# A change to a kernel

A Trainium2 kernel in raw Bass. Each change is traced through the code before it is run; then its result is given, and at the end why.

## The inputs

From the reference program:

~~~python
kernel_name = 'mk_adaln_d1_jaxref_r8_0d9c51'
~~~

The reference program's inputs, by name, type and shape:

~~~text
L0_attn_x: float32 [2, 1024, 256]
L0_attn_Wq: float32 [256, 256]
L0_attn_bq: float32 [256]
L0_attn_Wk: float32 [256, 256]
L0_attn_bk: float32 [256]
L0_attn_Wv: float32 [256, 256]
L0_attn_bv: float32 [256]
L0_attn_Wo: float32 [256, 256]
L0_attn_bo: float32 [256]
L0_ffn_gate_w: float32 [32, 256]
L0_ffn_w1: float32 [32, 256, 176]
L0_ffn_w2: float32 [32, 176, 256]
L0_ffn_w3: float32 [32, 256, 176]
L0_ffn_sw1: float32 [256, 352]
L0_ffn_sw2: float32 [352, 256]
L0_ffn_sw3: float32 [256, 352]
L0_c: float32 [2, 256]
L0_wmod: float32 [256, 1536]
~~~

## The kernel

This version passes the check below. Parts that the changes do not touch are left out, as marked.

~~~python
from contextlib import ExitStack
import numpy as np
import concourse.bass as bass
from concourse import mybir
F32 = mybir.dt.float32
BF16 = mybir.dt.bfloat16
U32 = mybir.dt.uint32
ALU = mybir.AluOpType
ACT = mybir.ActivationFunctionType
AX = mybir.AxisListType
P = 128
B, S, D = 2, 1024, 256
T = B * S
NT = T // P
BLK = 512
NB = T // BLK
TPB = BLK // P
H, HD = 16, 16
HG = 4
NG = H // HG
DC = D // P
E, TOPK, CAP, INTER = 32, 6, 256, 176
IB = INTER - P
SI = 2 * INTER
SM = [(0, 128), (128, 128), (256, SI - 256)]
NMOD = 6
NEG = -1.0e30
EPS = 1e-5
MIN_GATE = 0.25
Q_SCALE = float(HD) ** -0.5
VW = HD + 1
QPARTS = (0, 0, 1, 1, 0, 2)
KPARTS = (0, 1, 0, 1, 2, 0)
NPROD = len(QPARTS)
ROW_ALIBI = NPROD * HD
ROW_NMAX = ROW_ALIBI + 3
K_MAX = ROW_NMAX
K_EXP = ROW_NMAX + 2
SLOTS = E * CAP
SPT = SLOTS // P
SPE = CAP // P
RING = 4
COL_B = 2 * P
W13 = COL_B + 64 + IB
S_RING, M_RING, STACKS, VRING = 3, 2, 3, 3
UNITS = [(b, qb, g) for b in range(B) for qb in range(S // BLK) for g in range(NG)]
NU = len(UNITS)
def merge(*lists):
    at = sorted(((i + 1) / len(x), n, i) for n, x in enumerate(lists) for i in range(len(x)))
    return [lists[n][i] for _, n, i in at]
def plan():
    def maxes(u):
        return [("max", u, qt, hl, half) for qt in range(TPB) for hl in range(HG) for half in range(UNITS[u][1] + 1)]
    def exps(u):
        n, out = TPB * (UNITS[u][1] + 1), []
        for kt in range(n + 1):
            if kt < n:
                out += [("qk", u, kt, hl) for hl in range(HG)]
            if kt:
                out.append(("pv", u, kt - 1))
        return out
    def normed(tb):
        return [("ln", tb, pr) for pr in range(2)] + [("resid", tb)]
    def project(tb):
        return [("qkp", tb, s, c) for c in range(DC) for s in range(2)] + [("vp", tb, pr) for pr in range(2)]
    def close_x(tb):
        return [("ctxT", tb, 0), ("ctxT", tb, 1), ("wo", tb, 0), ("wo", tb, 1), ("ln2s", tb)]
    def close_h(tb):
        return [("ln2", tb), ("h2T", tb, 0), ("h2T", tb, 1), ("gate", tb)]
    def close_r(tb):
        return [("route", tb), ("pos", tb)]
    def shared(tb):
        return [("su", tb, m) for m in range(len(SM))] + [("sd", tb, pr) for pr in range(2)]
    items = [("stat", 0), ("mod",)] + normed(0) + project(0) + [("stk", 0), ("stk", 1)]
    items += [("stat", t) for t in range(1, NB)] + maxes(0) + [("nmax", 0)]
    for u in range(NU):
        tb, step, extra = u // NG, u % NG, []
        if u == 0:
            extra += [("row", b, k) for b in range(B) for k in range(2)] + [("wog",)]
        if step == 0 and tb:
# ... lines 81 to 87 left out
        ex = exps(u)
        if u + 1 < NU:
            cut = (len(ex) * 3) // 4
            items += merge(ex[:cut], maxes(u + 1), extra) + [("nmax", u + 1)] + ex[cut:]
        else:
            items += ex
        items.append(("ctx", u))
    s0, x, last = shared(0), close_x(NB - 1), NB - 1
    items += [("free",)] + x[:2] + s0[:1] + x[2:4] + s0[1:2] + x[4:] + s0[2:] + close_h(last) + shared(1)
    items += close_r(last) + shared(2) + shared(3)
    return items
def load_expert(sp, e, w1, w3, w2, w13_slot, w2_slot, loaded):
    w13 = w13_slot[:, 0:DC * W13].rearrange("p (c n) -> p c n", c=DC)
    for w, k in ((w1, 0), (w3, 1)):
        src = w[bass.ds(e, 1)].rearrange("e (c p) i -> p (e c) i", p=P)
        sp.dma_start(w13[:, :, P * k:P * (k + 1)], src[:, :, 0:P]).then_inc(loaded, 16)
        sp.dma_start(w13[:, :, COL_B + 64 * k:COL_B + 64 * k + IB], src[:, :, P:INTER]).then_inc(loaded, 16)
    sp.dma_start(w2_slot[:, 0, :], w2[bass.ds(e, 1), 0:P, :].rearrange("e p d -> (e p) d")).then_inc(loaded, 16)
    sp.dma_start(w2_slot[0:IB, 1, :], w2[bass.ds(e, 1), P:INTER, :].rearrange("e p d -> (e p) d")).then_inc(loaded, 16)
LOADS_PER_EXPERT = 6
def adaln_kernel(nc, x, Wq, bq, Wk, bk, Wv, bv, Wo, bo, gate_w, w1, w2, w3, sw1, sw2, sw3, c_in, wmod,
                 alibi, ones_rows, zero_row, masks, ident_in, tri_in, iota_in, tok_in, slot_init, out):
    ITEMS = plan()
    ORD, total = {}, {}
    for it in ITEMS:
        ORD[it] = total.get(it[0], 0)
        total[it[0]] = ORD[it] + 1
    VAR = {it: n for n, it in enumerate(i for i in ITEMS if i[0] in ("stat", "ln2s"))}
    READER = {"ln": "A", "qkp": "A", "vp": "D", "nmax": "A", "ctx": "D", "ctxT": "A", "wo": "D",
              "h2T": "A", "gate": "D", "pos": "D", "row": "D"}
    jobs = []
    for it in ITEMS:
        if it[0] == "mod":
            jobs += [("cT", "D"), ("gwT", "D"), ("modT", "D")]
        if it[0] in READER:
            jobs.append((it, READER[it[0]]))
    JOB = {n: j for j, (n, _) in enumerate(jobs)}
    seen, READ = {"A": 0, "D": 0}, []
    for _, r in jobs:
        seen[r] += 1
        READ.append((r, seen[r]))
    def upto(kind, accepts):
        return max(ORD[it] + 1 for it in ITEMS if it[0] == kind and accepts(it))
    def key_block(u, kt):
        return 2 * UNITS[u][0] + kt // TPB
    def diagonal(u, kt):
        j = kt - TPB * UNITS[u][1]
        return (j * P, True) if j >= 0 else (0, False)
    ctx = ExitStack()
    with ctx:
        def sb(name, shape, dt=F32):
            return ctx.enter_context(nc.sbuf_tensor(name, shape, dt))
        def sem(name):
            return ctx.enter_context(nc.semaphore(name))
        q_parts = [nc.dram_tensor(f"q_parts{i}", [3, D, S], BF16, kind="Internal").ap() for i in range(B)]
        k_parts = [nc.dram_tensor(f"k_parts{i}", [3, D, S], BF16, kind="Internal").ap() for i in range(B)]
        h2_rows = nc.dram_tensor("h2_rows", [T + CAP, D], F32, kind="Internal").ap()
        slot_table = nc.dram_tensor("slot_table", [SLOTS, 2], F32, kind="Internal").ap()
        bank = [ctx.enter_context(nc.psum_tensor(f"bank{i}", [P, 512], F32)) for i in range(8)]
# ... lines 147 to 151 left out
        iota_e = sb("iota_e", [P, E])
        tok_id = sb("tok_id", [P, NT])
# ... lines 154 to 165 left out
        ga, sb_row, cb1, gb, ga_bo = (sb(n, [P, B, D]) for n in ("ga", "sb_row", "cb1", "gb", "ga_bo"))
# ... lines 167 to 172 left out
        ctxT = sb("ctxT", [P, 2, 2 * DC * P])
        h2 = sb("h2", [P, TPB, D])
        h2T = sb("h2T", [P, DC, T])
        lg, sc_exp, score = (sb(n, [P, TPB, E]) for n in ("lg", "sc_exp", "score"))
        nlmax, esum, rsum = (sb(n, [P, TPB]) for n in ("nlmax", "esum", "rsum"))
        top = sb("top", [P, TPB, 8])
        topi = sb("topi", [P, TPB, 8], U32)
        topf = sb("topf", [P, TPB, 8])
        onehot = sb("onehot", [P, TPB, TOPK, E])
        onepos = sb("onepos", [P, TPB, TOPK, E])
        member = sb("member", [P, TPB, E], BF16)
        before = sb("before", [P, NT + 1, E], BF16)
        posk, addr, upper = (sb(n, [P, TPB, TOPK]) for n in ("posk", "addr", "upper"))
        slot_ix = sb("slot_ix", [P, NB, TPB, TOPK], U32)
        payload = sb("payload", [P, NB, TPB, TOPK, 2])
# ... lines 188 to 190 left out
        with ExitStack() as first:
            def sb1(name, shape, dt=F32):
                return first.enter_context(nc.sbuf_tensor(name, shape, dt))
# ... lines 194 to 236 left out
        job_full = sem("job_full")
        job_read = {"A": sem("job_read_act"), "D": sem("job_read_dve")}
        (set_up, c_exped, c_acted, wo_scaled, var_set, rstd_set, xhat_set, resid_set, parts_set,
         max_full, max_read, nm_set, score_full, exp_done, pv_done, ctxf_set, h2_set, nlmax_set, sexp_set,
         member_set, slots_set, su_full, sig_set, hid_set, sd_full, y_set, tabix_set, pads_set) = (sem(n) for n in (
             "set_up", "c_exped", "c_acted", "wo_scaled", "var_set", "rstd_set", "xhat_set", "resid_set", "parts_set", "max_full", "max_read", "nm_set", "score_full", "exp_done", "pv_done", "ctxf_set",
             "h2_set", "nlmax_set", "sexp_set", "member_set", "slots_set", "su_full", "sig_set", "hid_set",
             "sd_full", "y_set", "tabix_set", "pads_set"))
        e_staged, e_turned, e_xT, e_up, e_sig, e_hid, e_down, e_ob, e_gate0, e_gate = (sem(n) for n in (
            "e_staged", "e_turned", "e_xT", "e_up", "e_sig", "e_hid", "e_down", "e_ob", "e_gate0", "e_gate"))
        N_CONST = 12
        block = ctx.enter_context(nc.Block())
        def wait_read(eng, name):
            r, n = READ[JOB[name]]
            eng.wait_ge(job_read[r], n)
        def wait_full(eng, name):
            eng.wait_ge(job_full, JOB[name] + 1)
# ... lines 254 to 342 left out
            def begin(name):
                j = JOB[name]
                if j >= 2:
                    r, n = READ[j - 2]
                    pe.wait_ge(job_read[r], n)
                return job_bank[j % 2]
# ... lines 349 to 541 left out
            def turn(i, r):
                e = i * RING + r
                pe.wait_ge(e_x[r], 32 * i + 32)
                if not (isinstance(e, int) and e < 2):
                    pe.wait_ge(e_xT, e - 1)
                for c in range(DC):
                    for s in range(SPE):
                        ins = pe.transpose(bank[6 + r % 2][:, (SPE * c + s) * P:(SPE * c + s + 1) * P],
                                           xg[r][:, s, c * P:(c + 1) * P], ident[:, :])
                ins.then_inc(e_turned, 1)
# ... lines 552 to 567 left out
            def down(i, r):
                e = i * RING + r
                pe.wait_ge(e_hid, e + 1)
                if not (isinstance(e, int) and e < 2):
                    pe.wait_ge(e_ob, e - 1)
                for s in range(SPE):
                    o = bank[4 + r % 2][:, D * s:D * (s + 1)]
                    pe.matmul(o, hidA[r % 2][:, s * P:(s + 1) * P], w2_sb[r][:, 0, :], start=True, stop=False)
                    ins = pe.matmul(o, hidB[r % 2][:, s * P:(s + 1) * P], w2_sb[r][0:IB, 1, :], start=False, stop=True)
                ins.then_inc(e_down, 1)
            turn(0, 0)
            def body(i, first=False, last=False):
                for r in range(RING):
                    if not (last and r == RING - 1):
                        turn(i + (r + 1) // RING, (r + 1) % RING)
                    up(i, r)
                    if not (first and r == 0):
                        down(i if r else i - 1, (r - 1) % RING)
# ... lines 586 to 591 left out
        def _(act):
            act.wait_ge(l_c, 16)
            act.activation(c_exp_sb[:, :], c_sb[:, :], ACT.Exp, scale=-1.0).then_inc(c_exped, 1)
            for it in ITEMS:
# ... lines 596 to 626 left out
                elif kind == "qk":
# ... lines 628 to 633 left out
                    act.activation(p_t[:, m % 2, hl, q0:BLK], s_bank[ORD[it] % S_RING][:, q0:BLK],
                                   ACT.Exp).then_inc(exp_done, 1)
                elif kind == "ctxT":
                    _, tb, pr = it
                    wait_full(act, it)
                    if tb:
                        wait_full(act, ("wo", tb - 1, pr))
                    act.activation(ctxT[:, pr, :], job_bank[JOB[it] % 2][:, :], ACT.Copy).then_inc(job_read["A"], 1)
                elif kind == "h2T":
                    _, tb, pr = it
                    t0 = BLK * tb + 2 * P * pr
                    wait_full(act, it)
                    act.activation(h2T[:, :, t0:t0 + 2 * P],
                                   job_bank[JOB[it] % 2][:, :].rearrange("p (c t) -> p c t", c=DC),
                                   ACT.Copy).then_inc(job_read["A"], 1)
                elif kind == "route":
                    act.wait_ge(nlmax_set, it[1] + 1)
                    for i in range(TPB):
                        ins = act.activation(sc_exp[:, i, :], lg[:, i, :], ACT.Exp, bias=nlmax[:, i:i + 1],
                                             accum_out=esum[:, i:i + 1])
                    ins.then_inc(sexp_set, 1)
                elif kind == "su":
                    _, tb, m = it
                    n, rn = ORD[it], SM[m][1]
                    act.wait_ge(su_full, n + 1)
                    if n >= 2:
                        act.wait_ge(hid_set, n - 1)
                    act.activation(s_sig[0:rn, n % 2, :], bank[2 * (n % 2)][0:rn, :], ACT.Silu).then_inc(sig_set, 1)
            def sigs(i, r):
                e = i * RING + r
                act.wait_ge(e_up, e + 1)
                if not (isinstance(e, int) and e < 2):
                    act.wait_ge(e_hid, e - 1)
                act.activation(sigA[r % 2][:, :], bank[2 * (r % 2)][:, 0:CAP], ACT.Silu)
                act.activation(sigB[r % 2][:, :], bank[2 * (r % 2) + 1][0:IB, 0:CAP], ACT.Silu).then_inc(e_sig, 1)
            def gates(i, r):
                e = i * RING + r
                act.wait_ge(e_staged, e + 1)
                if not (isinstance(e, int) and e < 2):
                    act.wait_ge(e_gate, e - 1)
                for s in range(SPE):
                    ins = act.activation(gate_0[r % 2][:, s, :], gb[:, 0, :], ACT.Copy, scale=wt_st[r][:, 0, s:s + 1])
                ins.then_inc(e_gate0, 1)
            def body(i):
                for r in range(RING):
                    gates(i, r)
                    sigs(i, r)
# ... lines 681 to 684 left out
        def _(dve):
            chain = [0]
            def link(ins):
                chain[0] += 1
                ins.then_inc(dve_chain, 1)
                dve.wait_ge(dve_chain, chain[0])
            def split(it):
                n = ORD[it]
                wait_read(dve, it)
                v, pt = v32[:, n % 2, :], parts[:, n % 2, :, :]
                if n:
                    dve.wait_ge(parts_set, n)
                link(dve.tensor_tensor(res[:, :], v, pt[:, 0, :], ALU.subtract))
                link(dve.tensor_copy(pt[:, 1, :], res[:, :]))
                dve.tensor_tensor(pt[:, 2, :], res[:, :], pt[:, 1, :], ALU.subtract).then_inc(parts_set, 1)
            def gate_of(dst, src):
                link(dve.tensor_scalar(sign2[:, :], src, 0.0, 2.0, ALU.is_ge, ALU.mult))
                link(dve.tensor_scalar(sign[:, :], sign2[:, :], -1.0, None, ALU.add))
                link(dve.tensor_tensor(mag[:, :], src, sign[:, :], ALU.mult))
                return dve.scalar_tensor_tensor(out=dst, in0=mag[:, :], scalar=MIN_GATE, in1=sign[:, :],
                                                op0=ALU.max, op1=ALU.mult)
            def row_stats(tiles, into, n):
                if n:
                    dve.wait_ge(var_set, n)
                for i in range(TPB):
                    ins = dve.bn_stats(stats[:, i, :], x_sb[:, tiles + i, :])
                link(ins)
                for i in range(TPB):
                    ins = dve.bn_aggr(into[:, tiles + i, :], stats[:, i, :])
                ins.then_inc(var_set, 1)
            link(dve.memset(before[:, 0, :], 0.0))
            dve.wait_ge(c_exped, 1)
            link(dve.tensor_scalar(c_den[:, :], c_exp_sb[:, :], 1.0, None, ALU.add))
            link(dve.reciprocal(c_rec[:, :], c_den[:, :]))
            dve.tensor_tensor(c_act[:, :], c_sb[:, :], c_rec[:, :], ALU.mult).then_inc(c_acted, 1)
            for it in ITEMS:
                kind = it[0]
# ... lines 722 to 731 left out
                    dve.tensor_copy(cT[:, :, :], jb[:, 0:DC * B].rearrange("p (c b) -> p c b", c=DC)).then_inc(job_read["D"], 1)
# ... lines 733 to 738 left out
                    dve.tensor_scalar(ca1[:, :, :], jb[:, 1], 1.0, None, ALU.add).then_inc(job_read["D"], 1)
# ... lines 740 to 762 left out
                elif kind == "vp":
                    _, tb, pr = it
                    wait_full(dve, it)
                    if pr == 0:
                        if tb == 0:
                            dve.wait_ge(set_up, 1)
                        if tb >= VRING:
                            dve.wait_ge(pv_done, upto("pv", lambda i: key_block(i[1], i[2]) == tb - VRING))
                    for i in range(2):
                        ins = dve.tensor_tensor(v_aug[tb % VRING][:, 2 * pr + i, :, 0:HD],
# ... lines 773 to 775 left out
                elif kind == "max":
                    _, u, qt, hl, half = it
                    w = (qt + 1) * P if half == UNITS[u][1] else BLK
                    dve.wait_ge(max_full, ORD[it] + 1)
                    dve.reduce_max(rmax[:, half, qt, hl:hl + 1], m_bank[ORD[it] % M_RING][:, 0:w], AX.X).then_inc(max_read, 1)
                elif kind == "nmax":
                    u = it[1]
                    dve.wait_ge(max_read, upto("max", lambda i: i[1] == u))
                    if u:
                        wait_full(dve, ("nmax", u - 1))
                    m = rmax[:, 0]
                    if UNITS[u][1]:
                        m = rmax1[:, :, :]
                        link(dve.tensor_tensor(m, rmax[:, 0], rmax[:, 1], ALU.max))
                    link(dve.tensor_scalar(nm[:, :, 0, :], m, -1.0, None, ALU.mult))
                    dve.scalar_tensor_tensor(out=nm[:, :, 1, :], in0=m, scalar=-1.0, in1=nm[:, :, 0, :],
                                             op0=ALU.mult, op1=ALU.subtract).then_inc(nm_set, 1)
                elif kind == "ctx":
                    u = it[1]
                    b, qb, g = UNITS[u]
                    dve.wait_ge(pv_done, upto("pv", lambda i: i[1] == u))
                    if u:
                        wait_full(dve, ("ctx", u - 1))
                    dve.tensor_copy(ctx_f[:, :], pv_bank[:, :]).then_inc(ctxf_set, 1)
                    wait_full(dve, it)
                    if g == 0 and u:
                        wait_full(dve, ("ctxT", u // NG - 1, 1))
                    jb = job_bank[JOB[it] % 2][:, :].rearrange("p (t h d) -> p t h d", t=TPB, h=HG)
                    link(dve.reciprocal(ctx_r[:, :, :, :], jb[:, :, :, HD:HD + 1]))
                    dve.tensor_tensor(ctx_tok[:, :, HG * HD * g:HG * HD * (g + 1)].rearrange("p t (h d) -> p t h d", h=HG),
                                      jb[:, :, :, 0:HD], ctx_r[:, :, :, :].to_broadcast([P, TPB, HG, HD]),
                                      ALU.mult).then_inc(job_read["D"], 1)
                elif kind == "wo":
                    _, tb, pr = it
# ... lines 810 to 814 left out
                elif kind == "ln2s":
                    wait_read(dve, ("wo", it[1], 1))
                    row_stats(TPB * it[1], mv2, VAR[it])
                elif kind == "ln2":
                    tb = it[1]
                    dve.wait_ge(rstd_set, VAR[("ln2s", tb)] + 1)
                    if tb:
                        dve.wait_ge(l_h2, 16 * tb)
                        wait_full(dve, ("h2T", tb - 1, 1))
                    for i in range(TPB):
                        t = TPB * tb + i
                        ins = dve.tensor_scalar(h2[:, i, :], x_sb[:, t, :], mv2[:, t, 0:1], rstd2[:, t:t + 1],
                                                ALU.subtract, ALU.mult)
                    link(ins)
                    wait_read(dve, ("row", B - 1, 1))
                    for i in range(TPB):
                        ins = dve.tensor_tensor(h2[:, i, :], h2[:, i, :], cb1[:, tb // 2, :], ALU.mult)
                    link(ins)
                    for i in range(TPB):
                        ins = dve.tensor_tensor(h2[:, i, :], h2[:, i, :], sb_row[:, tb // 2, :], ALU.add)
                    ins.then_inc(h2_set, 1)
                elif kind == "gate":
                    wait_full(dve, it)
                    jb = job_bank[JOB[it] % 2][:, 0:TPB * E].rearrange("p (t e) -> p t e", t=TPB)
                    dve.tensor_copy(lg[:, :, :], jb).then_inc(job_read["D"], 1)
                    wait_read(dve, it)
                    dve.tensor_reduce(nlmax[:, :], lg[:, :, :], AX.X, ALU.max, negate=True).then_inc(nlmax_set, 1)
                elif kind == "route":
                    tb = it[1]
                    dve.wait_ge(sexp_set, tb + 1)
                    link(dve.reciprocal(rsum[:, :], esum[:, :]))
                    for i in range(TPB):
                        ins = dve.tensor_scalar(score[:, i, :], sc_exp[:, i, :], rsum[:, i:i + 1], None, ALU.mult)
                    link(ins)
                    for i in range(TPB):
                        ins = dve.max(top[:, i, :], score[:, i, :])
                    link(ins)
                    for i in range(TPB):
                        ins = dve.max_index(topi[:, i, :], top[:, i, :], score[:, i, :])
                    link(ins)
                    link(dve.tensor_copy(topf[:, :, :], topi[:, :, :]))
                    for i in range(TPB):
                        ins = dve.tensor_tensor(onehot[:, i, :, :],
                                                iota_e[:, :].rearrange("p (a e) -> p a e", a=1).to_broadcast([P, TOPK, E]),
                                                topf[:, i, 0:TOPK].rearrange("p (k a) -> p k a", a=1)
                                                .to_broadcast([P, TOPK, E]), ALU.is_equal)
                    link(ins)
                    if tb:
                        wait_full(dve, ("pos", tb - 1))
                    with nc.allow_low_precision(reason="counts up to one are exact"):
                        link(dve.tensor_reduce(member[:, :, :], onehot[:, :, :, :].rearrange("p t k e -> p t e k"),
                                               AX.X, ALU.add))
                    for i in range(TPB):
                        t = TPB * tb + i
                        ins = dve.tensor_tensor(before[:, t + 1, :], before[:, t, :], member[:, i, :], ALU.add)
                        if i < TPB - 1:
                            link(ins)
                    ins.then_inc(member_set, 1)
                elif kind == "pos":
                    tb = it[1]
                    wait_full(dve, it)
# ... lines 876 to 879 left out
                                                .to_broadcast([P, TOPK, E]), ALU.mult)
                    ins.then_inc(job_read["D"], 1)
                    wait_read(dve, it)
                    link(dve.tensor_reduce(posk[:, :, :], onepos[:, :, :, :], AX.X, ALU.add))
                    link(dve.tensor_scalar(upper[:, :, :], posk[:, :, :], float(P), float(1 - P * SPT), ALU.is_ge, ALU.mult))
                    link(dve.scalar_tensor_tensor(out=addr[:, :, :], in0=posk[:, :, :], scalar=float(SPT),
                                                  in1=upper[:, :, :], op0=ALU.mult, op1=ALU.add))
                    link(dve.tensor_scalar(upper[:, :, :], posk[:, :, :], float(CAP), float(2 * SLOTS), ALU.is_ge, ALU.mult))
                    link(dve.tensor_tensor(addr[:, :, :], addr[:, :, :], upper[:, :, :], ALU.add))
                    dve.scalar_tensor_tensor(out=slot_ix[:, tb, :, :], in0=topf[:, :, 0:TOPK], scalar=float(SPE),
                                             in1=addr[:, :, :], op0=ALU.mult, op1=ALU.add)
                    dve.tensor_copy(payload[:, tb, :, :, 1], top[:, :, 0:TOPK])
                    dve.tensor_copy(payload[:, tb, :, :, 0],
                                    tok_id[:, TPB * tb:TPB * (tb + 1)].rearrange("p (t a) -> p t a", a=1)
                                    .to_broadcast([P, TPB, TOPK])).then_inc(slots_set, 1)
                elif kind == "su":
                    _, tb, m = it
                    n, rn = ORD[it], SM[m][1]
                    dve.wait_ge(sig_set, n + 1)
                    if m == 0 and tb >= 2:
                        dve.wait_ge(sd_full, 2 * (tb - 1))
                    dve.tensor_tensor(s_hid[0:rn, tb % 2, m, :], s_sig[0:rn, n % 2, :], bank[2 * (n % 2) + 1][0:rn, :],
                                      ALU.mult).then_inc(hid_set, 1)
                elif kind == "sd":
                    _, tb, pr = it
                    n = ORD[it]
                    dve.wait_ge(sd_full, n + 1)
                    if n >= 2:
                        dve.wait_ge(l_y[n % 2], 16 * (n // 2))
# ... lines 909 to 923 left out
            def keep_xT(i, r):
                e = i * RING + r
                dve.wait_ge(e_turned, e + 1)
                if not (isinstance(e, int) and e < 2):
                    dve.wait_ge(e_up, e - 1)
                dve.tensor_copy(xgT[r % 2][:, :, :], bank[6 + r % 2][:, :].rearrange("p (c t) -> p c t", c=DC))\
                   .then_inc(e_xT, 1)
            def hids(i, r):
                e = i * RING + r
                dve.wait_ge(e_sig, e + 1)
                if not (isinstance(e, int) and e < 2):
                    dve.wait_ge(e_down, e - 1)
                dve.tensor_tensor(hidA[r % 2][:, :], sigA[r % 2][:, :], bank[2 * (r % 2)][:, CAP:2 * CAP], ALU.mult)
                dve.tensor_tensor(hidB[r % 2][:, :], sigB[r % 2][:, :], bank[2 * (r % 2) + 1][64:64 + IB, 0:CAP],
                                  ALU.mult).then_inc(e_hid, 1)
            def gates(i, r):
                e = i * RING + r
                dve.wait_ge(e_gate0, e + 1)
                if not (isinstance(e, int) and e < 2):
                    dve.wait_ge(e_ob, e - 1)
                for s in range(SPE):
                    ins = dve.scalar_tensor_tensor(out=gate_w_sb[r % 2][:, s, :], in0=gb[:, 1, :], scalar=wt_st[r][:, 1, s:s + 1],
                                                   in1=gate_0[r % 2][:, s, :], op0=ALU.mult, op1=ALU.add)
                ins.then_inc(e_gate, 1)
            def weigh(i, r):
                e = i * RING + r
                dve.wait_ge(e_down, e + 1)
                dve.wait_ge(e_gate, e + 1)
                if not (isinstance(e, int) and e < 2):
                    dve.wait_ge(e_added, 16 * SPE * (e - 1))
                dve.tensor_tensor(ob[r % 2][:, :, :], bank[4 + r % 2][:, :].rearrange("p (s d) -> p s d", s=SPE),
                                  gate_w_sb[r % 2][:, :, :], ALU.mult).then_inc(e_ob, 1)
            keep_xT(0, 0)
            def body(i, first=False, last=False):
                for r in range(RING):
                    if not (last and r == RING - 1):
                        keep_xT(i + (r + 1) // RING, (r + 1) % RING)
                    gates(i, r)
                    hids(i, r)
                    if not (first and r == 0):
                        weigh(i if r else i - 1, (r - 1) % RING)
# ... lines 965 to 970 left out
        def _(pool):
            chain = [0]
            def link(ins):
                chain[0] += 1
                ins.then_inc(pool_chain, 1)
                pool.wait_ge(pool_chain, chain[0])
            link(pool.memset(neg_half[:, :], -0.5))
            for v in v_aug:
                pool.memset(v[:, :, :, HD:VW], 1.0)
            pool.memset(zero_b[:, :], 0.0).then_inc(set_up, 1)
            for it in ITEMS:
# ... lines 982 to 985 left out
                    pool.wait_ge(var_set, VAR[it] + 1)
                    link(pool.tensor_scalar(var_e[:, t], mvx[:, t, 1], 1.0, EPS, ALU.mult, ALU.add))
                    pool.tensor_tensor(into[:, t], var_e[:, t], neg_half[:, :], ALU.pow).then_inc(rstd_set, 1)
                elif kind == "wog":
                    wait_read(pool, ("row", B - 1, 1))
                    pool.wait_ge(l_wvo, 32)
                    for b in range(B):
# ... lines 993 to 1005 left out
                        t = TPB * tb + i
                        ins = pool.tensor_tensor(x_sb[:, t, :], x_sb[:, t, :], ga_bo[:, tb // 2, :], ALU.add)
                    ins.then_inc(resid_set, 1)
                elif kind == "pos":
                    tb = it[1]
                    pool.wait_ge(slots_set, tb + 1)
                    pool.wait_ge(l_init, 48)
                    for i in range(TPB):
                        for k in range(TOPK):
                            pool.indirect_dma_start(
                                slot_table, bass.IndirectOffsetOnAxis(ap=slot_ix[:, tb, i, k:k + 1], axis=0),
                                payload[:, tb, i, k, :], None, bounds_check=SLOTS - 1, oob_is_err=False).then_inc(l_scat, 16)
                elif kind == "su" and ORD[it] == 0:
                    pool.wait_ge(l_sw, 16 * (2 + len(SM)))
                    for r in range(RING):
                        ins = pool.memset(w13_sb[r][:, 0:DC * W13].rearrange("p (c n) -> p c n", c=DC)[:, :, COL_B + IB:COL_B + 64], 0.0)
                    ins.then_inc(pads_set, 1)
            pool.wait_ge(tabix_set, 1)
            pool.wait_ge(l_h2, 16 * NB)
            for i in range(2):
                pool.wait_ge(l_y[i], 16 * total["sd"] // 2)
            def stage(i, r):
                e = i * RING + r
                if not (isinstance(e, int) and e < RING):
                    pool.wait_ge(e_turned, e - RING + 1)
                    pool.wait_ge(e_ob, e - RING + 1)
                pool.sem_inc(pool_at, 1)
                pool.tensor_copy(wt_st[r][:, :, :], tab_w[:, :, bass.ds(SPE * e, SPE)])
                pool.tensor_copy(idx_st[r][:, :], tab_ix[:, bass.ds(SPE * e, SPE)]).then_inc(e_staged, 1)
                pool.wait_ge(e_staged, e + 1)
                pool.sem_inc(pool_at, 1)
                for s in range(SPE):
                    pool.indirect_dma_start(xg[r][:, s, :], None, h2_rows,
                                            bass.IndirectOffsetOnAxis(ap=idx_st[r][:, s:s + 1], axis=0)).then_inc(e_x[r], 16)
            def add(i, r):
                e = i * RING + r
                pool.wait_ge(e_ob, e + 1)
                if not (isinstance(e, int) and e < 1):
                    pool.wait_ge(e_added, 16 * SPE * e)
                pool.sem_inc(pool_at, 1)
                pool.tensor_copy(idx_add[r % 2][:, :], tab_ix[:, bass.ds(SPE * e, SPE)]).then_inc(add_ix, 1)
                pool.wait_ge(add_ix, e + 1)
                pool.sem_inc(pool_at, 1)
                for s in range(SPE):
                    pool.indirect_dma_start(out, bass.IndirectOffsetOnAxis(ap=idx_add[r % 2][:, s:s + 1], axis=0),
                                            ob[r % 2][:, s, :], None, compute_op=ALU.add).then_inc(e_added, 16)
            AHEAD = 2
            for r in range(AHEAD):
                stage(0, r)
            def body(i, first=False, last=False):
                for r in range(RING):
                    if not (last and r >= RING - AHEAD):
                        stage(i + (r + AHEAD) // RING, (r + AHEAD) % RING)
                    if not (first and r == 0):
                        add(i if r else i - 1, (r - 1) % RING)
# ... lines 1061 to 1065 left out
def constants():
# ... lines 1067 to 1070 left out
    for _ in range(3):
# ... lines 1072 to 1078 left out
    return {
        "alibi": np.stack(alibi), "ones_rows": np.ones((3, HG, S), bf), "zero_row": np.zeros((1, D), np.float32),
        "masks": masks, "ident": np.eye(P, dtype=np.float32)[None], "tri": tri,
        "iota": np.tile(np.arange(E, dtype=np.float32), (P, 1)),
# ... lines 1083 to 1085 left out
_INS = ["L0_attn_x", "L0_attn_Wq", "L0_attn_bq", "L0_attn_Wk", "L0_attn_bk", "L0_attn_Wv", "L0_attn_bv", "L0_attn_Wo",
        "L0_attn_bo", "L0_ffn_gate_w", "L0_ffn_w1", "L0_ffn_w2", "L0_ffn_w3", "L0_ffn_sw1", "L0_ffn_sw2", "L0_ffn_sw3",
        "L0_c", "L0_wmod"]
def kernel(**inputs):
# ... lines 1090 to 1097 left out
    for name, a in {**data, **constants()}.items():
        a = _np.ascontiguousarray(a)
        arrays[f"in_{name}"] = a
        args.append(nc.dram_tensor(f"in_{name}", a.shape, _mybir.dt.from_np(a.dtype), kind="ExternalInput").ap())
    args.append(nc.dram_tensor("out_0", (T + CAP, D), _mybir.dt.float32, kind="ExternalOutput").ap())
# ... lines 1103 to 1106 left out
~~~

## The check

Each version is built for the chip and then run in the instruction-level simulator with its race detector on. The run must end, and the outputs must be finite and agree with the reference within bounds. A version can fail by a data race, a semaphore race, a deadlock, NaN or inf, wrong values, a read of memory that it has not written, or a refusal by the build. The simulator fills memory that was never written with NaN and refuses most reads of bytes that still belong to an earlier tile.

## Change 1, to the kernel above

~~~diff
--- before.py
+++ after.py
@@ -64,17 +64,18 @@
     def project(tb):
         return [("qkp", tb, s, c) for c in range(DC) for s in range(2)] + [("vp", tb, pr) for pr in range(2)]
     def close_x(tb):
-        return [("ctxT", tb, 0), ("ctxT", tb, 1), ("wo", tb, 0), ("wo", tb, 1), ("ln2s", tb)]
+        return [("ctxT", tb, 0), ("ctxT", tb, 1), ("wo", tb, 0), ("wo", tb, 1), ("ln2s", tb), ("ln2", tb)]
     def close_h(tb):
-        return [("ln2", tb), ("h2T", tb, 0), ("h2T", tb, 1), ("gate", tb)]
+        return [("h2T", tb, 0), ("h2T", tb, 1), ("gate", tb)]
     def close_r(tb):
-        return [("route", tb), ("pos", tb)]
+        return [("route", tb, n) for n in range(5)] + [("rank", tb), ("pos", tb)]
     def shared(tb):
         return [("su", tb, m) for m in range(len(SM))] + [("sd", tb, pr) for pr in range(2)]
     items = [("stat", 0), ("mod",)] + normed(0) + project(0) + [("stk", 0), ("stk", 1)]
-    items += [("stat", t) for t in range(1, NB)] + maxes(0) + [("nmax", 0)]
+    items += [("stat", t) for t in range(1, NB)] + maxes(0) + [("neg", 0), ("nmax", 0)]
     for u in range(NU):
-        tb, step, extra = u // NG, u % NG, []
+        tb, step = u // NG, u % NG
+        extra = [("ctx", u - 1)] if u else []
         if u == 0:
             extra += [("row", b, k) for b in range(B) for k in range(2)] + [("wog",)]
         if step == 0 and tb:
@@ -88,12 +89,12 @@
         ex = exps(u)
         if u + 1 < NU:
             cut = (len(ex) * 3) // 4
-            items += merge(ex[:cut], maxes(u + 1), extra) + [("nmax", u + 1)] + ex[cut:]
+            items += merge(ex[:cut], maxes(u + 1), extra) + [("neg", u + 1)] + ex[cut:-5] + [("nmax", u + 1)] + ex[-5:]
         else:
-            items += ex
-        items.append(("ctx", u))
+            items += merge(ex, extra)
+        items.append(("acc", u))
     s0, x, last = shared(0), close_x(NB - 1), NB - 1
-    items += [("free",)] + x[:2] + s0[:1] + x[2:4] + s0[1:2] + x[4:] + s0[2:] + close_h(last) + shared(1)
+    items += [("ctx", NU - 1), ("free",)] + x[:2] + s0[:1] + x[2:4] + s0[1:2] + x[4:] + s0[2:] + close_h(last) + shared(1)
     items += close_r(last) + shared(2) + shared(3)
     return items
 def load_expert(sp, e, w1, w3, w2, w13_slot, w2_slot, loaded):
@@ -237,10 +238,10 @@
         job_full = sem("job_full")
         job_read = {"A": sem("job_read_act"), "D": sem("job_read_dve")}
         (set_up, c_exped, c_acted, wo_scaled, var_set, rstd_set, xhat_set, resid_set, parts_set,
-         max_full, max_read, nm_set, score_full, exp_done, pv_done, ctxf_set, h2_set, nlmax_set, sexp_set,
-         member_set, slots_set, su_full, sig_set, hid_set, sd_full, y_set, tabix_set, pads_set) = (sem(n) for n in (
+         max_full, max_read, nm_set, score_full, exp_done, pv_done, ctxf_set, x2hat_set, h2_set, nlmax_set, sexp_set,
+         member_set, slots_set, route_step, ranks_set, su_full, sig_set, hid_set, sd_full, y_set, tabix_set, pads_set) = (sem(n) for n in (
              "set_up", "c_exped", "c_acted", "wo_scaled", "var_set", "rstd_set", "xhat_set", "resid_set", "parts_set", "max_full", "max_read", "nm_set", "score_full", "exp_done", "pv_done", "ctxf_set",
-             "h2_set", "nlmax_set", "sexp_set", "member_set", "slots_set", "su_full", "sig_set", "hid_set",
+             "x2hat_set", "h2_set", "nlmax_set", "sexp_set", "member_set", "slots_set", "route_step", "ranks_set", "su_full", "sig_set", "hid_set",
              "sd_full", "y_set", "tabix_set", "pads_set"))
         e_staged, e_turned, e_xT, e_up, e_sig, e_hid, e_down, e_ob, e_gate0, e_gate = (sem(n) for n in (
             "e_staged", "e_turned", "e_xT", "e_up", "e_sig", "e_hid", "e_down", "e_ob", "e_gate0", "e_gate"))
@@ -646,7 +647,7 @@
                     act.activation(h2T[:, :, t0:t0 + 2 * P],
                                    job_bank[JOB[it] % 2][:, :].rearrange("p (c t) -> p c t", c=DC),
                                    ACT.Copy).then_inc(job_read["A"], 1)
-                elif kind == "route":
+                elif kind == "route" and it[2] == 0:
                     act.wait_ge(nlmax_set, it[1] + 1)
                     for i in range(TPB):
                         ins = act.activation(sc_exp[:, i, :], lg[:, i, :], ACT.Exp, bias=nlmax[:, i:i + 1],
@@ -712,7 +713,6 @@
                 for i in range(TPB):
                     ins = dve.bn_aggr(into[:, tiles + i, :], stats[:, i, :])
                 ins.then_inc(var_set, 1)
-            link(dve.memset(before[:, 0, :], 0.0))
             dve.wait_ge(c_exped, 1)
             link(dve.tensor_scalar(c_den[:, :], c_exp_sb[:, :], 1.0, None, ALU.add))
             link(dve.reciprocal(c_rec[:, :], c_den[:, :]))
@@ -778,7 +778,7 @@
                     w = (qt + 1) * P if half == UNITS[u][1] else BLK
                     dve.wait_ge(max_full, ORD[it] + 1)
                     dve.reduce_max(rmax[:, half, qt, hl:hl + 1], m_bank[ORD[it] % M_RING][:, 0:w], AX.X).then_inc(max_read, 1)
-                elif kind == "nmax":
+                elif kind == "neg":
                     u = it[1]
                     dve.wait_ge(max_read, upto("max", lambda i: i[1] == u))
                     if u:
@@ -790,13 +790,15 @@
                     link(dve.tensor_scalar(nm[:, :, 0, :], m, -1.0, None, ALU.mult))
                     dve.scalar_tensor_tensor(out=nm[:, :, 1, :], in0=m, scalar=-1.0, in1=nm[:, :, 0, :],
                                              op0=ALU.mult, op1=ALU.subtract).then_inc(nm_set, 1)
-                elif kind == "ctx":
+                elif kind == "acc":
                     u = it[1]
-                    b, qb, g = UNITS[u]
                     dve.wait_ge(pv_done, upto("pv", lambda i: i[1] == u))
                     if u:
                         wait_full(dve, ("ctx", u - 1))
                     dve.tensor_copy(ctx_f[:, :], pv_bank[:, :]).then_inc(ctxf_set, 1)
+                elif kind == "ctx":
+                    u = it[1]
+                    g = UNITS[u][2]
                     wait_full(dve, it)
                     if g == 0 and u:
                         wait_full(dve, ("ctxT", u // NG - 1, 1))
@@ -825,14 +827,7 @@
                         t = TPB * tb + i
                         ins = dve.tensor_scalar(h2[:, i, :], x_sb[:, t, :], mv2[:, t, 0:1], rstd2[:, t:t + 1],
                                                 ALU.subtract, ALU.mult)
-                    link(ins)
-                    wait_read(dve, ("row", B - 1, 1))
-                    for i in range(TPB):
-                        ins = dve.tensor_tensor(h2[:, i, :], h2[:, i, :], cb1[:, tb // 2, :], ALU.mult)
-                    link(ins)
-                    for i in range(TPB):
-                        ins = dve.tensor_tensor(h2[:, i, :], h2[:, i, :], sb_row[:, tb // 2, :], ALU.add)
-                    ins.then_inc(h2_set, 1)
+                    ins.then_inc(x2hat_set, 1)
                 elif kind == "gate":
                     wait_full(dve, it)
                     jb = job_bank[JOB[it] % 2][:, 0:TPB * E].rearrange("p (t e) -> p t e", t=TPB)
@@ -840,36 +835,37 @@
                     wait_read(dve, it)
                     dve.tensor_reduce(nlmax[:, :], lg[:, :, :], AX.X, ALU.max, negate=True).then_inc(nlmax_set, 1)
                 elif kind == "route":
-                    tb = it[1]
-                    dve.wait_ge(sexp_set, tb + 1)
-                    link(dve.reciprocal(rsum[:, :], esum[:, :]))
-                    for i in range(TPB):
-                        ins = dve.tensor_scalar(score[:, i, :], sc_exp[:, i, :], rsum[:, i:i + 1], None, ALU.mult)
-                    link(ins)
-                    for i in range(TPB):
-                        ins = dve.max(top[:, i, :], score[:, i, :])
-                    link(ins)
-                    for i in range(TPB):
-                        ins = dve.max_index(topi[:, i, :], top[:, i, :], score[:, i, :])
-                    link(ins)
-                    link(dve.tensor_copy(topf[:, :, :], topi[:, :, :]))
-                    for i in range(TPB):
-                        ins = dve.tensor_tensor(onehot[:, i, :, :],
-                                                iota_e[:, :].rearrange("p (a e) -> p a e", a=1).to_broadcast([P, TOPK, E]),
-                                                topf[:, i, 0:TOPK].rearrange("p (k a) -> p k a", a=1)
-                                                .to_broadcast([P, TOPK, E]), ALU.is_equal)
-                    link(ins)
-                    if tb:
-                        wait_full(dve, ("pos", tb - 1))
-                    with nc.allow_low_precision(reason="counts up to one are exact"):
-                        link(dve.tensor_reduce(member[:, :, :], onehot[:, :, :, :].rearrange("p t k e -> p t e k"),
-                                               AX.X, ALU.add))
-                    for i in range(TPB):
-                        t = TPB * tb + i
-                        ins = dve.tensor_tensor(before[:, t + 1, :], before[:, t, :], member[:, i, :], ALU.add)
-                        if i < TPB - 1:
-                            link(ins)
-                    ins.then_inc(member_set, 1)
+                    _, tb, n = it
+                    if n:
+                        dve.wait_ge(route_step, 5 * tb + n)
+                    if n == 0:
+                        dve.wait_ge(sexp_set, tb + 1)
+                        if tb:
+                            dve.wait_ge(slots_set, tb)
+                        link(dve.reciprocal(rsum[:, :], esum[:, :]))
+                        for i in range(TPB):
+                            ins = dve.tensor_scalar(score[:, i, :], sc_exp[:, i, :], rsum[:, i:i + 1], None, ALU.mult)
+                    elif n == 1:
+                        for i in range(TPB):
+                            ins = dve.max(top[:, i, :], score[:, i, :])
+                    elif n == 2:
+                        for i in range(TPB):
+                            ins = dve.max_index(topi[:, i, :], top[:, i, :], score[:, i, :])
+                    elif n == 3:
+                        dve_copy = dve.tensor_copy(topf[:, :, :], topi[:, :, :])
+                        link(dve_copy)
+                        for i in range(TPB):
+                            ins = dve.tensor_tensor(onehot[:, i, :, :],
+                                                    iota_e[:, :].rearrange("p (a e) -> p a e", a=1).to_broadcast([P, TOPK, E]),
+                                                    topf[:, i, 0:TOPK].rearrange("p (k a) -> p k a", a=1)
+                                                    .to_broadcast([P, TOPK, E]), ALU.is_equal)
+                    else:
+                        if tb:
+                            wait_full(dve, ("pos", tb - 1))
+                        with nc.allow_low_precision(reason="counts up to one are exact"):
+                            ins = dve.tensor_reduce(member[:, :, :], onehot[:, :, :, :].rearrange("p t k e -> p t e k"),
+                                                    AX.X, ALU.add)
+                    ins.then_inc(route_step, 1)
                 elif kind == "pos":
                     tb = it[1]
                     wait_full(dve, it)
@@ -880,18 +876,7 @@
                                                 .to_broadcast([P, TOPK, E]), ALU.mult)
                     ins.then_inc(job_read["D"], 1)
                     wait_read(dve, it)
-                    link(dve.tensor_reduce(posk[:, :, :], onepos[:, :, :, :], AX.X, ALU.add))
-                    link(dve.tensor_scalar(upper[:, :, :], posk[:, :, :], float(P), float(1 - P * SPT), ALU.is_ge, ALU.mult))
-                    link(dve.scalar_tensor_tensor(out=addr[:, :, :], in0=posk[:, :, :], scalar=float(SPT),
-                                                  in1=upper[:, :, :], op0=ALU.mult, op1=ALU.add))
-                    link(dve.tensor_scalar(upper[:, :, :], posk[:, :, :], float(CAP), float(2 * SLOTS), ALU.is_ge, ALU.mult))
-                    link(dve.tensor_tensor(addr[:, :, :], addr[:, :, :], upper[:, :, :], ALU.add))
-                    dve.scalar_tensor_tensor(out=slot_ix[:, tb, :, :], in0=topf[:, :, 0:TOPK], scalar=float(SPE),
-                                             in1=addr[:, :, :], op0=ALU.mult, op1=ALU.add)
-                    dve.tensor_copy(payload[:, tb, :, :, 1], top[:, :, 0:TOPK])
-                    dve.tensor_copy(payload[:, tb, :, :, 0],
-                                    tok_id[:, TPB * tb:TPB * (tb + 1)].rearrange("p (t a) -> p t a", a=1)
-                                    .to_broadcast([P, TPB, TOPK])).then_inc(slots_set, 1)
+                    dve.tensor_reduce(posk[:, :, :], onepos[:, :, :, :], AX.X, ALU.add).then_inc(ranks_set, 1)
                 elif kind == "su":
                     _, tb, m = it
                     n, rn = ORD[it], SM[m][1]
@@ -975,6 +960,7 @@
                 ins.then_inc(pool_chain, 1)
                 pool.wait_ge(pool_chain, chain[0])
             link(pool.memset(neg_half[:, :], -0.5))
+            pool.memset(before[:, 0, :], 0.0)
             for v in v_aug:
                 pool.memset(v[:, :, :, HD:VW], 1.0)
             pool.memset(zero_b[:, :], 0.0).then_inc(set_up, 1)
@@ -986,6 +972,12 @@
                     pool.wait_ge(var_set, VAR[it] + 1)
                     link(pool.tensor_scalar(var_e[:, t], mvx[:, t, 1], 1.0, EPS, ALU.mult, ALU.add))
                     pool.tensor_tensor(into[:, t], var_e[:, t], neg_half[:, :], ALU.pow).then_inc(rstd_set, 1)
+                elif kind == "ln2":
+                    tb = it[1]
+                    pool.wait_ge(x2hat_set, tb + 1)
+                    h2b = lambda v: v[:, tb // 2:tb // 2 + 1, :].to_broadcast([P, TPB, D])
+                    link(pool.tensor_tensor(h2[:, :, :], h2[:, :, :], h2b(cb1), ALU.mult))
+                    pool.tensor_tensor(h2[:, :, :], h2[:, :, :], h2b(sb_row), ALU.add).then_inc(h2_set, 1)
                 elif kind == "wog":
                     wait_read(pool, ("row", B - 1, 1))
                     pool.wait_ge(l_wvo, 32)
@@ -1006,8 +998,30 @@
                         t = TPB * tb + i
                         ins = pool.tensor_tensor(x_sb[:, t, :], x_sb[:, t, :], ga_bo[:, tb // 2, :], ALU.add)
                     ins.then_inc(resid_set, 1)
+                elif kind == "rank":
+                    tb = it[1]
+                    pool.wait_ge(route_step, 5 * (tb + 1))
+                    for i in range(TPB):
+                        t = TPB * tb + i
+                        ins = pool.tensor_tensor(before[:, t + 1, :], before[:, t, :], member[:, i, :], ALU.add)
+                        if i < TPB - 1:
+                            link(ins)
+                    ins.then_inc(member_set, 1)
                 elif kind == "pos":
                     tb = it[1]
+                    pool.wait_ge(ranks_set, tb + 1)
+                    pool.wait_ge(member_set, tb + 1)
+                    link(pool.tensor_scalar(upper[:, :, :], posk[:, :, :], float(P), float(1 - P * SPT), ALU.is_ge, ALU.mult))
+                    link(pool.scalar_tensor_tensor(out=addr[:, :, :], in0=posk[:, :, :], scalar=float(SPT),
+                                                   in1=upper[:, :, :], op0=ALU.mult, op1=ALU.add))
+                    link(pool.tensor_scalar(upper[:, :, :], posk[:, :, :], float(CAP), float(2 * SLOTS), ALU.is_ge, ALU.mult))
+                    link(pool.tensor_tensor(addr[:, :, :], addr[:, :, :], upper[:, :, :], ALU.add))
+                    pool.scalar_tensor_tensor(out=slot_ix[:, tb, :, :], in0=topf[:, :, 0:TOPK], scalar=float(SPE),
+                                              in1=addr[:, :, :], op0=ALU.mult, op1=ALU.add)
+                    pool.tensor_copy(payload[:, tb, :, :, 1], top[:, :, 0:TOPK])
+                    pool.tensor_copy(payload[:, tb, :, :, 0],
+                                     tok_id[:, TPB * tb:TPB * (tb + 1)].rearrange("p (t a) -> p t a", a=1)
+                                     .to_broadcast([P, TPB, TOPK])).then_inc(slots_set, 1)
                     pool.wait_ge(slots_set, tb + 1)
                     pool.wait_ge(l_init, 48)
                     for i in range(TPB):
@@ -1028,7 +1042,7 @@
                 e = i * RING + r
                 if not (isinstance(e, int) and e < RING):
                     pool.wait_ge(e_turned, e - RING + 1)
-                    pool.wait_ge(e_ob, e - RING + 1)
+                    pool.wait_ge(e_gate, e - RING + 1)
                 pool.sem_inc(pool_at, 1)
                 pool.tensor_copy(wt_st[r][:, :, :], tab_w[:, :, bass.ds(SPE * e, SPE)])
                 pool.tensor_copy(idx_st[r][:, :], tab_ix[:, bass.ds(SPE * e, SPE)]).then_inc(e_staged, 1)
@@ -1049,7 +1063,7 @@
                 for s in range(SPE):
                     pool.indirect_dma_start(out, bass.IndirectOffsetOnAxis(ap=idx_add[r % 2][:, s:s + 1], axis=0),
                                             ob[r % 2][:, s, :], None, compute_op=ALU.add).then_inc(e_added, 16)
-            AHEAD = 2
+            AHEAD = 3
             for r in range(AHEAD):
                 stage(0, r)
             def body(i, first=False, last=False):
~~~

### Trace

1. The diff, in order.
 - `plan`: `ln2` moves from `close_h` to `close_x`; `route` becomes five items plus `rank`; `nmax` splits into `neg` and `nmax`; `ctx` splits into `acc` and `ctx`, with `ctx(u-1)` heading the extras of unit u.
 - New semaphores: `x2hat_set`, `route_step`, `ranks_set`.
 - ACT: `route` runs only for `it[2] == 0`.
 - DVE: the `before[:, 0]` memset goes; `neg`, `acc`, `ctx` branches; `ln2` stops after normalisation; `route` in pieces; `pos` stops at `posk`.
 - Pool: memset of `before[:, 0]`; scale and shift of `h2`; `rank` adds; slot arithmetic and `payload`.
 - Tail: `stage` waits on `e_gate` instead of `e_ob`; `AHEAD` 2 to 3.

2. Lists. For a `qb` 0 unit, n = 4, so `exps` has 4 + 3*5 + 1 = 20 items and cut = 15. `ex[15:-5]` is empty and `ex[-5:]` holds 5, so nothing is lost or repeated. For `qb` 1, n = 8: 4 + 7*5 + 1 = 40, cut = 30, giving 30 + 5 + 5. `neg(u+1)` follows all of `maxes(u+1)`, and `nmax(u+1)` precedes unit u+1. The last unit merges its extras, so `ctx(14)` is present, and `ctx(15)` stands before `free`. All 16 `ctx` items exist once.

3. `neg`. DVE waits `max_read`, then `wait_full(("nmax", u - 1))`. `nmax(u-1)` is before unit u-1 in the list while `neg(u)` is inside it. That wait protects `nm`, and no cycle forms.

4. `acc` and `ctx`. `acc(u)` waits for every pv of u and for `ctx(u-1)` full, then copies `pv_bank` to `ctx_f`. PE `ctx(u-1)` lies inside unit u, ahead of `acc(u)`, so the wait is reachable and `ctx_f` is free. DVE `ctx(4)` waits for `ctxT(0,1)`. In the old list `ctx(4)` ended unit 4, so `ctxT(0,1)` had to be listed no later than unit 4; the new `ctx(4)` is in unit 5. `ctx(3)` heads unit 4's extras, ahead of `ctxT(0,0)`. The bank parity and read counts are derived from `ITEMS`, so they follow the move.

5. Can pv of unit u+1 overwrite `pv_bank` before `acc(u)` copies it? Take the last unit, whose only extra is `ctx(14)`: its merge key is 1.0, after the 40 items of its `exps`, which include `("pv",15,0)` and `("pv",15,1)`. Formerly `ctx(14)` preceded both on PE, and its necessary dependence on `ctxf_set` could have covered the bank. Now pv needs its own wait on `ctxf_set`. The PE branch for pv is left out. No printed line demonstrates the missing wait, so this remains a risk and not a finding.

6. `ln2`. DVE waits `rstd_set`, `l_h2 >= 16*tb` and the previous `h2T`, writes `h2`, and increments `x2hat_set`. Pool waits `x2hat_set >= tb+1`, multiplies with `link`, adds, and increments `h2_set`. The removed `wait_read(("row", B - 1, 1))` guarded `cb1` and `sb_row`; their reader is now Pool, whose `wog` in unit 0 makes the same wait earlier. `h2b` broadcasts [P,1,D] to [P,4,D], with batch `tb // 2` as before. Pool's `ln2s` precedes its `ln2`, so DVE can get `rstd_set`. All operands are SBUF.

7. `before`. The Pool memset comes ahead of `zero_b`'s `set_up` increment, and Pool has later linked waits before `rank(0)`. The Trainium skill warns that consecutive Pool instructions do not synchronise cores, but completion of an instruction covers all eight cores, so the later waits on younger completions answer that warning. Adds i = 0, 1, 2 are linked; add i = 3 increments `member_set`. For tb = 1, `before[:,4]` comes from that add, and Pool `pos(0)` waited `member_set >= 1`. For tb = 3 the last write is `before[:,16]`, inside NT + 1 = 17.

8. `route_step`. For tb = 0 increments reach 1, 2, 3, 4, 5; stage n waits n. For tb = 2 the waits are 11 to 14, and Pool waits 15. Each handoff score, top, topi, onehot thus has a wait; `topf` to `onehot` keeps its link. The `member` handoff to Pool is the fifth increment. Only DVE increments the semaphore. The ACT branch fires once per tb, so `sexp_set` still reaches tb+1.

9. Reuse across blocks. `route(tb,0)` waits `slots_set >= tb`, by which point Pool has finished reading `top`, `topf` and `posk` of tb-1. `member` is rewritten after PE `pos(tb-1)` is full and after that same `slots_set`, which follows Pool's `member_set` wait. `onehot` is read by DVE `pos`, whose completion is waited through `wait_read`. Does the wait loop back? Pool `pos(tb-1)` needs `ranks_set >= tb`, issued by DVE `pos(tb-1)` earlier. No cycle.

10. Pool `pos`. `ranks_set` covers `posk`; `rank`'s wait covers `topf` and `top`. The chain upper, addr, upper, addr is linked at each step. The final three writes finish by the `slots_set` increment, and Pool waits `slots_set >= tb+1` before the indirect DMAs. Next block's writes of `upper` and `addr` follow that wait. The arithmetic is unchanged, fp32 into U32. Is `scalar_tensor_tensor` legal on Pool? The operands are SBUF, so the PSUM ban is not met; the Trainium skill does not say more about that form.

11. `stage`. Reusing slot r for expert e needs readers of e-4 gone. `xg[r]` and `idx_st[r]` are covered by `e_turned >= e-3`: the turn waited both gathers. `wt_st[r]` is read by ACT `gates` and DVE `gates`; DVE waits `e_gate0` and increments `e_gate`, so `e_gate >= e-3` covers both. `e_ob` protected nothing further in these buffers.

12. `AHEAD` = 3. Prologue stages 0, 1, 2; the first body stages 3, 4, 5, 6. At e = 4 the waits are 1. A middle trip, staging 11 before `add(7)`, needs turn and gate of expert 7; that gate needs `e_ob >= 6`, weigh of expert 5, which needs adds only through expert 3. `add(5)` and `add(6)` are already issued. The last body skips r >= 1 and stages expert 31 at r = 0, so all 32 are staged. The loop driver is left out.

13. Weighing. Visible dependencies close, including the moved `row` wait and slot reuse. The riskiest access is pv writing `pv_bank` ahead of `ctx`; its bank guard is in left-out PE lines, and if missing there it would be a race. Next is the Pool operand form. The riskiest printed reuse, `wt_st` with three experts ahead, is closed by `pool.wait_ge(e_gate, e - RING + 1)`. The forecast is a pass, with real doubt from the PE branch.

Verdict before the run: it passes the check (chance of passing: 71 in 100).

### Result

The version was refused by the build.

~~~text
ValueError: I-7308: Engine Pool is invalid for TensorScalarPtr instruction. Must be DVE. A scalar_tensor_tensor runs only on the Vector engine (DVE), and the compiler refuses the program. Use nc.vector.scalar_tensor_tensor
  line 1117, in kernel: adaln_kernel(nc, *args)
  line 955, in adaln_kernel: @block.gpsimd
  line 1015, in _: link(pool.scalar_tensor_tensor(out=addr[:, :, :], in0=posk[:, :, :], scalar=float(SPT),
~~~

## Trying a fix

The message says that a `scalar_tensor_tensor` runs only on the Vector engine: its `TensorScalarPtr` instruction is invalid for Pool. Line 1015 is the first such call in the Pool branch for `pos`, the write of `addr`. The change moved the slot arithmetic from `dve` to `pool` and renamed the calls unaltered. Step 10 of the trace only asked about legality. Operands in SBUF satisfy the PSUM rule but do not make an engine accept every instruction.

The write of `slot_ix` a few lines later is the same slip, hidden because the build stops at the first. A repair must supply both multiply-adds in forms Pool takes: `tensor_scalar`, then a linked `tensor_tensor`. Returning them to `dve` would undo the move and split the chain across engines. After the last `addr` sum, `upper` is free to hold the second product.

~~~diff
--- before.py
+++ after.py
@@ -1013,10 +1013,10 @@
                     pool.wait_ge(member_set, tb + 1)
                     link(pool.tensor_scalar(upper[:, :, :], posk[:, :, :], float(P), float(1 - P * SPT), ALU.is_ge, ALU.mult))
-                    link(pool.scalar_tensor_tensor(out=addr[:, :, :], in0=posk[:, :, :], scalar=float(SPT),
-                                                   in1=upper[:, :, :], op0=ALU.mult, op1=ALU.add))
+                    link(pool.tensor_scalar(addr[:, :, :], posk[:, :, :], float(SPT), None, ALU.mult))
+                    link(pool.tensor_tensor(addr[:, :, :], addr[:, :, :], upper[:, :, :], ALU.add))
                     link(pool.tensor_scalar(upper[:, :, :], posk[:, :, :], float(CAP), float(2 * SLOTS), ALU.is_ge, ALU.mult))
                     link(pool.tensor_tensor(addr[:, :, :], addr[:, :, :], upper[:, :, :], ALU.add))
-                    pool.scalar_tensor_tensor(out=slot_ix[:, tb, :, :], in0=topf[:, :, 0:TOPK], scalar=float(SPE),
-                                              in1=addr[:, :, :], op0=ALU.mult, op1=ALU.add)
+                    link(pool.tensor_scalar(upper[:, :, :], topf[:, :, 0:TOPK], float(SPE), None, ALU.mult))
+                    pool.tensor_tensor(slot_ix[:, tb, :, :], upper[:, :, :], addr[:, :, :], ALU.add)
                     pool.tensor_copy(payload[:, tb, :, :, 1], top[:, :, 0:TOPK])
                     pool.tensor_copy(payload[:, tb, :, :, 0],
~~~

Both forms already stand in the Pool branch, and no printed Pool call of the refused form remains. Each product is linked before its sum, and `upper` is overwritten only after the linked sum that read it. The values are small whole numbers, so splitting the multiply-add rounds nothing away. New risks are the fp32 sum written to U32 by `tensor_tensor`, and whatever the refusal hid: the bank guard of pv, on left-out lines. A pass is likelier than not. Chance of passing: 77 in 100.

The patched version was refused by the build.

~~~text
AssertionError: tensor_tensor on nc.gpsimd: an integer add needs in0, in1 and out of one dtype, got dt.float32, dt.float32 and dt.uint32 (neuron-cc: NCC_EBIR028 "Integer TensorTensor operation add requires matching dtypes for all operands"); convert first, or use nc.vector.tensor_tensor
  line 1117, in kernel: adaln_kernel(nc, *args)
  line 955, in adaln_kernel: @block.gpsimd
  line 1020, in _: pool.tensor_tensor(slot_ix[:, tb, :, :], upper[:, :, :], addr[:, :, :], ALU.add)
~~~

### A second try, on top of the first

The first fault is gone: the build now passes both replaced multiply-adds of `addr` and stops at line 1020. There the first patch itself fell short, because its last `tensor_tensor` wrote the sum of `upper` and `addr`, both float32, straight into `slot_ix`, declared U32. The message calls that an integer add on Pool and wants `in0`, `in1` and `out` of one dtype; it got float32, float32 and uint32. The original `scalar_tensor_tensor` on DVE converted on its write, and the split form kept that output.

A repair can finish the sum in float32 and convert afterwards. `addr` can take the sum in place, linked, and a `tensor_copy` can then write `slot_ix`. The other Pool adds printed in `rank`, `ln2` and `resid` write back to the tensor they read, without U32.

~~~diff
--- before.py
+++ after.py
@@ -1018,5 +1018,6 @@
                     link(pool.tensor_tensor(addr[:, :, :], addr[:, :, :], upper[:, :, :], ALU.add))
                     link(pool.tensor_scalar(upper[:, :, :], topf[:, :, 0:TOPK], float(SPE), None, ALU.mult))
-                    pool.tensor_tensor(slot_ix[:, tb, :, :], upper[:, :, :], addr[:, :, :], ALU.add)
+                    link(pool.tensor_tensor(addr[:, :, :], upper[:, :, :], addr[:, :, :], ALU.add))
+                    pool.tensor_copy(slot_ix[:, tb, :, :], addr[:, :, :])
                     pool.tensor_copy(payload[:, tb, :, :, 1], top[:, :, 0:TOPK])
                     pool.tensor_copy(payload[:, tb, :, :, 0],
~~~

The add now has three float32 operands, and the link finishes it before the copy reads `addr`. The sums are whole, positive numbers far below 2^24, so the conversion to U32 keeps every slot index. `slot_ix` is still written before the copy that increments `slots_set`, on which the indirect DMAs wait. Risks left are a refusal of the converting copy on Pool, which seems unlikely, and races or waits on left-out lines, such as the guard of `pv_bank`. Chance of passing: 79 in 100.

The patched version passed the check.

The pass confirms both splits, with the sum finished in float32 before conversion; the patched version was not run on a chip. The patch cures the fault for the check and keeps the arithmetic on Pool, giving up two fused instructions for five. No further place shows. "both replaced multiply-adds of `addr`" is false: `addr` had one, now two instructions. "whole, positive numbers" should include 0, which `posk` and `topf` of 0 give.

## Why change 1 failed

An instruction form is tied to the engines that accept it, wherever its operands lie; the builder states this for the fused multiply-add. Before change 1 these lines were under `dve`, which runs that form and converts its result to U32 on the write. Pool adds a second rule, shown by the first try's run: a `tensor_tensor` add into an integer output needs that same dtype for both inputs, so here the conversion is left to a `tensor_copy` after the float32 add.

On a chip. The build refuses this version, so no program exists and nothing reaches a chip.

The trace in hindsight. Step 10 asked the deciding question, "Is `scalar_tensor_tensor` legal on Pool?", and met it only with the PSUM ban, which tests operand memory and not whether the engine runs the form. The printed code gave a warning: before change 1 every printed `scalar_tensor_tensor` was under `dve`, while the printed `pool` compute used `tensor_scalar`, `tensor_tensor`, `tensor_copy` and `memset`. That was grounds for a heavier doubt than step 13 gave the form, though proof needed the builder's rule. The same step noted "fp32 into U32" as unchanged arithmetic, but whether Pool converts on that write was also a question of the form.

Step 13 ranked the `pv_bank` order above the operand form, though the form is refused whatever the schedule. The patch does not touch the order of `pv` and `acc`, so the patched version keeps it, and its run reported no race there. The counts in steps 2, 8 and 12 hold when recounted.

To carry over. When compute is moved from the Vector engine to Pool, check each instruction form against what Pool accepts, apart from operand memory: `scalar_tensor_tensor` is refused there, and so is a `tensor_tensor` add of float32 into U32, while `tensor_scalar`, a float32 `tensor_tensor` and a converting `tensor_copy` were accepted.
